# A change to a kernel

A Trainium2 kernel in raw Bass. Each change is traced through the code before it is run; then its result is given, and at the end why.

## The inputs

From the reference program:

~~~python
kernel_name = 'mk_sandwich_d1_jaxref_r8_b0f2b5'
~~~

The reference program's inputs, by name, type and shape:

~~~text
L0_attn_x: float32 [8, 256, 256]
L0_attn_Wq: float32 [256, 256]
L0_attn_Wk: float32 [256, 64]
L0_attn_Wv: float32 [256, 64]
L0_attn_Wo: float32 [256, 256]
L0_attn_b_out: float32 [256]
L0_ffn_w_router: float32 [8, 256]
L0_ffn_wg: float32 [8, 640, 256]
L0_ffn_wu: float32 [8, 640, 256]
L0_ffn_wd: float32 [8, 256, 640]
L0_ffn_sg: float32 [2, 640, 256]
L0_ffn_su: float32 [2, 640, 256]
L0_ffn_sd: float32 [2, 256, 640]
~~~

## The kernel

This version passes the check below. Parts that the changes do not touch are left out, as marked.

~~~python
from contextlib import ExitStack
import concourse.bass as bass
from concourse import mybir
F32 = mybir.dt.float32
F32R = mybir.dt.float32r
BF16 = mybir.dt.bfloat16
U32 = mybir.dt.uint32
ALU = mybir.AluOpType
ACT = mybir.ActivationFunctionType
AXX = mybir.AxisListType.X
P = 128
NB = 8
NT = 16
# ... lines 14 to 27 left out
LAST = len(CHUNKS)
# ... lines 29 to 34 left out
START = -18
LAG = 16
EARLY = 55
JOIN = 64
# ... lines 39 to 60 stand in the diff
    return [c[0] for c in CHUNKS].index(q)
def narrow(c):
    return DENSE <= c < LAST and UNITS[sequence(c) - 1][1] == 1
def wide_of(c):
# ... lines 65 to 69 left out
def splits():
    at, first = [0], {}
# ... lines 72 to 76 left out
    for q in range(1, NK + 2):
        for m in range(IC):
            use = first.get((q, m), LAST + m)
            w = max([n for n in range(min(use, LAST)) if at[n] <= at[min(use, LAST)] - AHEAD] + [DENSE - 2])
# ... lines 81 to 83 left out
            out.setdefault(c, []).append((q, m))
    return out
def plan():
    out = []
# ... lines 88 to 94 stand in the diff
                for what, at in stages.items():
# ... lines 96 to 101 stand in the diff
        for o in ORDER.split():
            if o == "2" and 0 <= n < 64:
                out.append(("pass2", n))
            if o == "x" and 0 <= n < 64:
                out.append(("exp", n))
            if o == "a":
                out.extend(("early", k) for k in firsts)
            if o == "d":
                out.extend(("tops", k) for k in firsts)
            if o == "b":
                out.extend(("late", k) for k in firsts)
            if o == "l":
                out.extend(("lates", k) for k in firsts)
            if o == "w" and 0 <= n - 2 < 64:
                out.append(("weigh", n - 2))
            if o == "W" and 0 <= n - 2 < 64 and n % 2:
# ... lines 118 to 129 stand in the diff
                        out.append(("neg", k // 4, 0))
                        halves.append([k // 4, 1])
            if o in ("m1", "m2", "m3"):
                for h in halves[:1]:
                    if h[1] == int(o[1]):
                        out.append(("neg", h[0], h[1]))
# ... lines 136 to 154 left out
    for c in range(NC + 4):
# ... lines 156 to 191 left out
        if c < NC + 1:
# ... lines 193 to 195 left out
            out.extend(("o_stats", i) for i in done)
        elif c == NC + 1:
            for t in range(4):
                out.append(("last", LAST4 + t))
            out.extend(("finish", LAST4 + t) for t in range(4))
    return out
def banks(stages):
    use, after, lates, pair, count, ring, crossed = {}, {}, {}, {}, [0] * 8, [3, 4, 5, 6], 0
# ... lines 204 to 210 stand in the diff
            for m in range(n):
                ring.remove(b + m)
                ring.append(b + m)
            if n == 2:
# ... lines 215 to 229 left out
        elif s[0] in ("rank", "token", "xt", "cross"):
# ... lines 231 to 239 left out
class Waits:
    def __init__(self, eng):
        self.eng, self.known = eng, {}
    def wait_ge(self, sem, value):
        if value > self.known.get(sem, 0):
            self.eng.wait_ge(sem, value)
            self.known[sem] = value
def build(nc, x, xt, wqkv, wo, bout, wr, wsh, wa, wb, wc, rope, cf32, cbf, crf, out):
    ctx = ExitStack()
    with ctx:
        def sem(name):
            return ctx.enter_context(nc.semaphore(name))
        def sb(name, shape, dt, stack=ctx):
            return stack.enter_context(nc.sbuf_tensor(name, shape, dt))
        PS = ctx.enter_context(nc.psum_tensor("PS", [P, 4096], F32))
        def bank(b, lo=0, hi=512):
            return PS[:, 512 * b + lo:512 * b + hi]
# ... lines 257 to 268 left out
        CF = sb("CF", [P, 512], F32)
        identf = CF[:, 0:128]
# ... lines 271 to 277 left out
        CR = sb("CR", [P, 256], BF16)
        ES = sb("ES", [P, NT, NE], F32)
        CMB = sb("CMB", [P, NT, NE], F32)
# ... lines 281 to 288 stand in the diff
        BB = sb("BB", [1, 3, 256], BF16, behind)
        BR = sb("BR", [1, 2, 256], F32, behind)
        B3 = sb("B3", [P, 256], BF16, behind)
        ones3 = sb("ones3", [P, 128], BF16, behind)
        EW = sb("EW", [P, NT, 2 * NE], F32, behind)
        behind.close()
# ... lines 295 to 297 left out
        def ab(name, shape, dt):
            return sb(name, shape, dt, att)
        QC = ab("QC", [P, 2, 32, 64], BF16)
        KC = ab("KC", [P, 2, NG, 2, 64], BF16)
        WQ = ab("WQ", [P, 2, 384], F32)
        ROPE = ab("ROPE", [P, 2, 16], F32)
        mean = ab("mean", [P, P], F32)
        RQ = ab("RQ", [P, 2, 384], F32)
        RA = ab("RA", [P, 2, 320], F32)
        RB = ab("RB", [P, 2, 320], F32)
        RR = ab("RR", [P, 2, 320], F32)
# ... lines 309 to 317 stand in the diff
        NBF = ab("NBF", [P, 2, 48], BF16)
        PF = ab("PF", [P, 3, 1536], F32)
        CB = ab("CB", [P, 166], BF16)
# ... lines 321 to 330 left out
        early = ExitStack()
# ... lines 332 to 336 left out
        late = ExitStack()
# ... lines 338 to 342 left out
        SG = sb("SG", [P, 3, 128], F32)
# ... lines 344 to 364 left out
        WIDX = sb("WIDX", [P, NK], U32)
        XG = sb("XG", [P, 2, 2, 256], F32)
        XGH = sb("XGH", [P, 2, 512], F32R)
# ... lines 368 to 379 stand in the diff
        d_sh = [sem(f"d_sh{k}") for k in range(3)]
        d_xn, d_xg, d_ys = ([sem(f"{n}{k}") for k in range(2)] for n in ("d_xn", "d_xg", "d_ys"))
        d_yg = [sem(f"d_yg{i}") for i in range(NT)]
        picked = [sem(f"picked{k}") for k in range(2)]
        dn4, l_acc = sem("dn4"), sem("l_acc")
# ... lines 385 to 391 stand in the diff
        o_st, o_mv, o_ve, o_rs, o_n, o_y = (sem(n) for n in ("o_st", "o_mv", "o_ve", "o_rs", "o_n", "o_y"))
        r_a, r_r = sem("r_a"), sem("r_r")
        q_1, q_2, q_3, q_4 = (sem(f"q_{k}") for k in range(1, 5))
        k_1, k_2, k_3, k_4, k_5 = (sem(f"k_{k}") for k in range(1, 6))
        v_1 = sem("v_1")
        n_0, n_1, n_2, n_3 = (sem(f"n_{k}") for k in range(4))
        right0, top0, laid, n_m, scored, expd, pv, sums, zeroed, ev = (sem(n) for n in ("right0", "top0", "laid", "n_m", "scored", "expd", "pv", "sums", "zeroed", "ev"))
        wrs, w_hi, w_lo, h_hi, h_lo, dn, rt, x_hi, ymix = (
            sem(n) for n in ("wrs", "w_hi", "w_lo", "h_hi", "h_lo", "dn", "rt", "x_hi", "ymix"))
        silu, rs_, w_idx, lay = sem("silu"), sem("slots"), sem("w_idx"), sem("lay")
        stages = plan()
        use, after, lates = banks(stages)
# ... lines 404 to 410 stand in the diff
                    KC[:, T, :, :, :].rearrange("p h u (s d) -> p h u s d", d=8))
        def dense(c):
            return not DENSE <= c < LAST
        def both(c, src):
            n = wide_of(c)
            if narrow(c):
                o = src[:, 0:2 * n].rearrange("p (i m f) -> p i m f", m=2, f=128)
# ... lines 418 to 423 left out
        def mixed(e, c):
            if 0 <= c:
                b, k = use["up", c, 1] if dense(c) else use["up", c]
                e.wait_ge(free[b], k)
# ... lines 428 to 435 left out
        def read(e, key):
            if key in use:
                b, k = use[key]
                e.wait_ge(free[b], k)
        def made(e, key):
            if key in use:
                b, k = use[key]
                e.wait_ge(full[b], k)
        block = ctx.enter_context(nc.Block())
        @block.tensor
        def _(eng):
            e = Waits(eng)
            def mm(o, l, r, start, stop=True):
                return eng.matmul(o, l, r, start=start, stop=stop, skip_group_check=True)
            def take(key):
                b, k = use[key]
                e.wait_ge(free[b], k - 1)
                e.wait_ge(n_m, after.get(key, 0))
                return b
            def half_turn(key, src, idn):
                c = take(key)
                for k in range(2):
                    t = eng.transpose(bank(c, 128 * k, 128 * k + 128), src[:, 128 * k:128 * k + 128], idn)
                t.then_inc(full[c], 1)
# ... lines 460 to 464 left out
            def tops(k, c, a):
                for j in range(2):
                    at = 256 * j + 128 * a
                    t = mm(bank(c, at, at + 128), heads(k, a, 0, 128)[:, j, :], side(k, a, 0, 128), False)
                return t
            def turned(n):
# ... lines 471 to 477 left out
            def early(k):
# ... lines 479 to 485 left out
            def pass2(n):
                for a in range(2):
                    e.wait_ge(d_nm[a], 16 * (n // 4 + 1))
# ... lines 489 to 493 left out
                mm(v[:, 0, :, :], side(n, 0, 128, 256), heads(n, 0, 128, 256), True).then_inc(right0, 1)
# ... lines 495 to 497 left out
                mm(o[0], side(n, 0, 0, 128), heads(n, 0, 0, 256), True).then_inc(scored, 1)
                e.wait_ge(right0, n + 1)
                mm(v[:, 1, :, :], side(n, 1, 128, 256), heads(n, 1, 128, 256), False).then_inc(scored, 1)
# ... lines 501 to 503 left out
            def late(k):
                c, f0, f1, m = lates[k]
                cs = (c, c + 1)
                e.wait_ge(free[c], f0)
                e.wait_ge(free[c + 1], f1)
# ... lines 509 to 516 left out
            def weigh(n):
# ... lines 518 to 521 left out
                if m == 0:
                    e.wait_ge(ev, h)
                for kb in range(2):
                    for r in range(4):
                        j, a = r // 2, r % 2
# ... lines 527 to 533 stand in the diff
                q, ic, n = CHUNKS[c]
                hi, lo = WH[q % 2], WL[q % 2]
                if c < 2:
                    e.wait_ge(expd, 64)
                e.wait_ge(w_lo, IC * q + ic + n)
                if dense(c):
# ... lines 540 to 542 left out
                    for m in range(2):
                        o = bank(take(("up", c, m)))
                        k6 = 0
                        for k in range(2):
                            at = 768 * ic + 256 * k + 128 * m
# ... lines 548 to 552 left out
                        t.then_inc(full[use["up", c, m][0]], 1)
# ... lines 554 to 567 left out
                else:
                    for m in range(2):
                        o = bank(b, 256 * m, 256 * m + 256)
                        k6 = 0
                        for k in range(2):
                            at = 768 * ic + 256 * k + 128 * m
# ... lines 574 to 585 left out
            def down(c):
# ... lines 587 to 591 left out
                for k in range(parts):
                    b = 4 + k // 2 if dense(c) else 4 + q % 2
                    lies = 0 if narrow(c) else k % 2
                    at = 768 * (ic + k) + 512 if narrow(c) else 768 * ic + 512
# ... lines 596 to 623 left out
            def turn_block(k):
# ... lines 625 to 627 left out
                for q in range(n):
                    for h in range(2):
                        at = 128 * n * h + 128 * q
                        t = eng.transpose(bank(c, at, at + 128), XG[:, k % 2, q, 128 * h:128 * h + 128], identf)
                t.then_inc(full[c], 1)
            for s in stages:
                what, i = s[0], s[1]
                if what == "mean":
                    e.wait_ge(zero, 1)
                    e.wait_ge(d_wq, 16)
                    c = take(s)
                    for k in range(2):
                        t = mm(bank(c, 0, 384), mean[:, :], WQ[:, k, :], k == 0, k == 1)
                    t.then_inc(full[c], 1)
# ... lines 642 to 648 stand in the diff
                    t.then_inc(full[c], 1)
                elif what == "early":
                    early(i)
                elif what == "late":
                    late(i)
                elif what == "turn":
# ... lines 655 to 657 left out
                    for T in range(2):
                        t = eng.transpose(o[0:48, 128 * T:128 * T + 128], NBF[:, T, :], ident)
                    t.then_inc(full[c], 1)
                elif what == "pass2":
# ... lines 662 to 687 stand in the diff
                    e.wait_ge(wrs, 2)
                    c = take(s)
                    for k in range(2):
                        for a in (XH, XL):
                            t = mm(bank(c, 0, 16), a[:, k, 128 * i:128 * i + 128], WRX[:, k, :, :].rearrange("p a e -> p (a e)"),
# ... lines 693 to 700 left out
                elif what == "ring" and s[1][0] == 6:
                    e.wait_ge(ev, 32)
# ... lines 703 to 709 left out
        def _(eng):
            e = Waits(eng)
            eng.dma_start(WQ[:, :, :], wqkv.rearrange("(k p) n -> p k n", p=P)).then_inc(d_wq, 16)
            eng.dma_start(CF[:, :], cf32).then_inc(d_cf, 16)
            def copy(o, i):
                return eng.activation(o, i, ACT.Copy)
# ... lines 716 to 722 stand in the diff
                    made(e, ("f_qkv", i))
                    e.wait_ge(f_rs, i + 1)
                    e.wait_ge(r_a, i - 1)
                    e.wait_ge(v_1, i - 1)
                    eng.activation(RQ[:, i % 2, :], bank(c, 0, 384), ACT.Copy, scale=RS[:, i:i + 1]).then_inc(free[c], 1)
                elif what == "k_first":
                    T, r, vb, v, R, Rt, Q, K = parts_of(i)
                    e.wait_ge(r_r, i + 1)
                    e.wait_ge(zero, 5)
                    e.wait_ge(d_k[T], 16 * (i // 2))
                    copy(K[:, :, 0, 1:6:2, :], R[:, 32:40, :].unsqueeze(2).broadcast_to([P, 8, 3, 8])).then_inc(k_1, 1)
                elif what == "k_third":
                    T, r, vb, v, R, Rt, Q, K = parts_of(i)
                    e.wait_ge(k_2, i + 1)
                    copy(K[:, :, 0, 2:5:2, :], Rt[:, 32:40, :].unsqueeze(2).broadcast_to([P, 8, 2, 8])).then_inc(k_3, 1)
                elif what == "k_twice":
                    T = i % 2
                    e.wait_ge(k_5, i + 1)
                    copy(KC[:, T, :, 1, 0:48], KC[:, T, :, 0, 0:48]).then_inc(k_4, 1)
                elif what == "turned":
                    made(e, ("turn", i))
                    for a in range(2):
                        e.wait_ge(d_nm[a], 16 * (i - 1))
                    copy(NMT[:, i % 2, :], bank(c, 0, 128).bitcast(BF16)[0:48, :]).then_inc(free[c], 1)
                elif what == "exp":
                    e.wait_ge(scored, 2 * i + 2)
                    e.wait_ge(pv, i - 2)
                    eng.activation(PF[:, i % 3, :], PS[:, 0:1536], ACT.Exp, scale=SCALE).then_inc(expd, 1)
# ... lines 751 to 762 stand in the diff
                    e.wait_ge(d_xn[i % 2], 16 * (i // 2))
                    copy(YY[:, i % 2, :], bank(c, 0, 256)).then_inc(b_y, 1)
                    eng.activation(bank(c, 0, 256), bank(c, 0, 256), ACT.Square, accum_out=BN[:, 16 + i, 0:1]).then_inc(free[c], 1)
                elif what == "b_norm2":
                    e.wait_ge(c_nb, i + 1)
                    eng.activation(YY[:, i % 2, :], X1[:, i, :], ACT.Identity, bias=BN[:, 16 + i, 1:2], scale=RS[:, 32 + i:33 + i]).then_inc(c_x2, 1)
                elif what == "b_high":
# ... lines 770 to 772 left out
                elif what == "b_kept":
                    made(e, ("b_route", i))
                    copy(EW[:, i, :], bank(c, 0, 16)).then_inc(free[c], 1)
                elif what == "split":
# ... lines 777 to 788 left out
                    copy(WH[q % 2][:, 768 * m:768 * m + 768], RAW[raw_of(q)][:, 768 * m:768 * m + 768]).then_inc(w_hi, 1)
                elif what == "up":
# ... lines 791 to 795 left out
                    eng.activation(ss, both(i, bank(b))[0], ACT.Silu).then_inc(free[b] if dense(i) else silu, 1)
                elif what == "hh":
                    n = wide_of(i)
                    e.wait_ge(dn, i - 3)
                    if narrow(i):
                        made(e, ("cross", i))
                        copy(HH[:, i % 4, 0:n], bank(use["cross", i][0], 0, n)).then_inc(h_hi, 1)
                    else:
                        mixed(e, i)
                        copy(HH[:, i % 4, 0:n], HF[:, i % 2, 0:n]).then_inc(h_hi, 1)
                elif what == "xt":
# ... lines 807 to 810 left out
                    copy(XGH[:, i % 2, 0:n], bank(c, 0, n)).then_inc(x_hi, 1)
                elif what == "down" and not dense(i) and ends(i):
# ... lines 813 to 818 left out
                    copy(YO[:, q % 2, 0:n, :].rearrange("p q d -> p (q d)"), bank(b, 0, 256 * n)).then_inc(free[b], 1)
# ... lines 820 to 825 left out
        def _(eng):
# ... lines 827 to 829 left out
            def rope_part(i):
                T, r, vb, v, R, Rt, Q, K = parts_of(i)
# ... lines 832 to 839 left out
                eng.tensor_tensor(rb[:, :, 1, :], qk[:, :, 0, :], S[:, :, 1, :], ALU.mult).then_inc(r_a, 1)
            def first(i):
                T, r, vb, v, R, Rt, Q, K = parts_of(i)
# ... lines 843 to 845 left out
                e.wait_ge(zero, 5)
                e.wait_ge(d_q[T], 16 * (i // 2))
                eng.tensor_copy(Q[:, :, 0:3, :], R[:, 0:32, :].unsqueeze(2).broadcast_to([P, 32, 3, 8])).then_inc(q_1, 1)
            def second(i):
                T, r, vb, v, R, Rt, Q, K = parts_of(i)
# ... lines 851 to 853 left out
                eng.tensor_tensor(Rt[:, 32:40, :], R[:, 32:40, :], K[:, :, 0, 1, :], ALU.subtract).then_inc(k_2, 1)
            def third(i):
                T, r, vb, v, R, Rt, Q, K = parts_of(i)
                e.wait_ge(q_2, i + 1)
                eng.tensor_copy(Q[:, :, 3:5, :], Rt[:, 0:32, :].unsqueeze(2).broadcast_to([P, 32, 2, 8])).then_inc(q_3, 1)
                e.wait_ge(q_3, i + 1)
                eng.tensor_tensor(Q[:, :, 5, :], Rt[:, 0:32, :], Q[:, :, 3, :], ALU.subtract).then_inc(q_4, 1)
            def fourth(i):
                T, r, vb, v, R, Rt, Q, K = parts_of(i)
                e.wait_ge(k_3, i + 1)
                eng.tensor_tensor(K[:, :, 0, 0, :], Rt[:, 32:40, :], K[:, :, 0, 2, :], ALU.subtract).then_inc(k_5, 1)
            def maxima(k, part):
# ... lines 866 to 868 left out
                if part == 0:
                    c = use["early", k][0]
                    made(e, ("early", k))
                    eng.tensor_reduce(o, bank(c).rearrange("p (h t) -> p h t", t=128), AXX, ALU.max, negate=True).then_inc(free[c], 1)
                else:
                    c = lates[k][0]
# ... lines 875 to 891 stand in the diff
                    src = BO if k == 2 else WO[:, k, :]
                    eng.bn_stats(BN[:, 48 + k, :], src[:, :]).then_inc(wo_s, 1)
                    e.wait_ge(wo_s, 2 * k + 1)
                    eng.bn_aggr(MV[:, 48 + k, :], BN[:, 48 + k, :]).then_inc(wo_s, 1)
                    e.wait_ge(wo_s, 2 * k + 2)
                    eng.tensor_scalar(src[:, :], src[:, :], MV[:, 48 + k, 0:1], None, ALU.subtract, ALU.bypass).then_inc(wo_c, 1)
# ... lines 898 to 913 left out
            def pick(part, k):
# ... lines 915 to 917 left out
                sg, s1, s2 = SG[:, 0, w], SG[:, 1, w], SG[:, 2, w]
# ... lines 919 to 947 left out
            def places():
# ... lines 949 to 951 left out
                eng.scalar_tensor_tensor(out=CUM[:, :, :], in0=BASE[:, :, :], scalar=1.0 / 256, in1=NBK[:, :, :], op0=ALU.mult, op1=ALU.add).then_inc(lay, 1)
                eng.tensor_scalar(BACK1[:, 0, :], NBK[:, 0, :], 256.0, None, ALU.mult, ALU.bypass)
                eng.tensor_scalar(BACK1[:, 1, :], BASE[:, 1, :], 0.5, None, ALU.mult, ALU.bypass).then_inc(lay, 1)
                eng.tensor_tensor(SL[:, :, :], rank, BASE[:, 0, :].unsqueeze(1).broadcast_to([P, NT, NE]), ALU.add)
                e.wait_ge(lay, 3)
                eng.tensor_scalar(FST[:, 0:1], CUM[:, 0, 7:8], 2.0, float(SUB - NE), ALU.mult, ALU.max).then_inc(lay, 1)
                eng.tensor_tensor(EQ[:, :, :], rank, BACK1[:, 0, :].unsqueeze(1).broadcast_to([P, NT, NE]), ALU.is_ge).then_inc(free[c], 1)
                eng.scalar_tensor_tensor(out=BACK1[:, 2, :], in0=CUM[:, 0, :], scalar=-256.0, in1=BACK1[:, 1, :], op0=ALU.mult, op1=ALU.add).then_inc(lay, 1)
                e.wait_ge(lay, 4)
                eng.tensor_scalar(FST[:, 1:2], FST[:, 0:1], 128.0, None, ALU.mult, ALU.bypass).then_inc(lay, 1)
# ... lines 962 to 971 left out
            def choose(k):
# ... lines 973 to 1030 left out
                elif k == 13:
                    eng.tensor_tensor(GE[:, :, :, :], units.rearrange("p (w k) -> p w k", w=2).unsqueeze(3).broadcast_to([P, 2, NK, NE]),
                                      CUM[:, :, :].unsqueeze(2).broadcast_to([P, 2, NK, NE]), ALU.is_ge)
                    eng.tensor_tensor(EQ[:, :, :], EQ[:, :, :], CMB[:, :, :], ALU.mult).then_inc(rt, 1)
# ... lines 1035 to 1037 left out
                    eng.scalar_tensor_tensor(out=EB[:, 0, :], in0=EB[:, 0, :], scalar=NE - 0.5, in1=EB[:, 0, :], op0=ALU.is_lt, op1=ALU.mult).then_inc(rs_, 1)
# ... lines 1039 to 1041 left out
                    eng.tensor_scalar(EB[:, 0, :], EB[:, 0, :], float(NE - 1), float(P), ALU.min, ALU.mult).then_inc(rs_, 1)
# ... lines 1043 to 1046 left out
                elif k == 20:
                    c = use["token", 0][0]
                    made(e, ("token", 0))
                    eng.tensor_copy(IDS[:, :], bank(c, 0, 2 * SUB)).then_inc(free[c], 1)
                    e.wait_ge(free[c], use["token", 0][1])
# ... lines 1052 to 1059 left out
            def up(c):
# ... lines 1061 to 1072 left out
                eng.tensor_tensor(hf, ss, both(c, bank(b))[1], ALU.mult).then_inc(free[b], 1)
            def combine(c):
                tg = (c if c < DENSE else c - LAST) // IC
                e.wait_ge(dn, c + 1)
                for q in range(4):
# ... lines 1078 to 1085 left out
                    if q % 2:
                        t.then_inc(free[b], 1)
            def mix(i):
                tg, q = i // 4, i % 4
                b, k = use["down", IC * tg, 4 + q // 2]
                e.wait_ge(free[b], k)
                e.wait_ge(rt, 23)
                e.wait_ge(d_yg[i], 32)
                for k in range(2):
                    e.wait_ge(ymix, 2 * i + k)
                    eng.scalar_tensor_tensor(out=ACC[:, i, :], in0=YG[:, i % (NT - 1), k, :], scalar=WAB[:, k, i:i + 1], in1=ACC[:, i, :],
                                             op0=ALU.mult, op1=ALU.add).then_inc(ymix, 1)
            for s in stages:
                what, i = s[0], s[1]
                if what == "mean":
                    c = use[s][0]
                    made(e, s)
# ... lines 1103 to 1109 stand in the diff
                    eng.bn_aggr(MV[:, i, :], BN[:, i, :]).then_inc(f_mv, 1)
                elif what == "f_rope":
                    rope_part(i)
                elif what == "f_first":
                    first(i)
                elif what == "f_second":
                    second(i)
                elif what == "f_third":
                    third(i)
                elif what == "f_fourth":
                    fourth(i)
                elif what == "tops":
# ... lines 1122 to 1129 stand in the diff
                    eng.scalar_tensor_tensor(out=X1[:, i, :], in0=YY[:, i % 2, :], scalar=RS[:, 16 + i:17 + i], in1=X1[:, i, :],
                                             op0=ALU.mult, op1=ALU.add).then_inc(b_x1, 1)
                elif what == "b_stats2":
                    e.wait_ge(b_x1, i + 1)
                    eng.bn_stats(BN[:, 32 + i, :], X1[:, i, :]).then_inc(c_st, 1)
                elif what == "b_dev2":
                    e.wait_ge(c_st, i + 1)
                    eng.bn_aggr(MV[:, 32 + i, :], BN[:, 32 + i, :]).then_inc(c_mv, 1)
                elif what == "b_low":
                    c, k = use["b_turn2", i]
                    e.wait_ge(c_xh, i + 1)
                    eng.tensor_tensor(XL[:, :, 128 * i:128 * i + 128], bank(c, 0, 256).rearrange("p (k t) -> p k t", k=2),
                                      XH[:, :, 128 * i:128 * i + 128].bitcast(F32), ALU.subtract).then_inc(free[c], 1)
# ... lines 1143 to 1155 left out
                elif what == "hl":
                    n = wide_of(i)
                    e.wait_ge(h_hi, i + 1)
                    if narrow(i):
                        c = use["cross", i][0]
                        eng.tensor_tensor(HL[:, i % 4, 0:n], bank(c, 0, n), HH[:, i % 4, 0:n].bitcast(F32), ALU.subtract).then_inc(free[c], 1)
                    else:
                        eng.tensor_tensor(HL[:, i % 4, 0:n], HF[:, i % 2, 0:n], HH[:, i % 4, 0:n].bitcast(F32), ALU.subtract).then_inc(h_lo, 1)
                elif what == "xt":
# ... lines 1165 to 1167 left out
                    eng.tensor_tensor(XGL[:, i % 2, 0:n], bank(c, 0, n), XGH[:, i % 2, 0:n].bitcast(F32), ALU.subtract).then_inc(free[c], 1)
# ... lines 1169 to 1173 left out
                elif what == "o_stats":
                    q = i % 4
                    b, k = use["down", LAST + IC * (i // 4), 4 + q // 2]
                    e.wait_ge(free[b], k)
# ... lines 1178 to 1200 left out
        def _(eng):
            e = Waits(eng)
            eng.memset(mean[:, :], 1.0 / 256).then_inc(zero, 1)
            eng.memset(mhalf[:, :], -0.5)
            eng.memset(QC[:, :, :, 48:64], 0.0).then_inc(zero, 1)
            eng.memset(KC[:, :, :, :, 48:64], 0.0).then_inc(zero, 1)
            e.wait_ge(zero, 3)
            eng.memset(KC[:, :, :, :, 48:51], 1.0)
            e.wait_ge(d_cb, 16)
            for T in range(2):
                own = slice(51 + 3 * T, 54 + 3 * T)
                eng.tensor_copy(QC[:, T, :, own], CB[:, 160:163].unsqueeze(1).broadcast_to([P, 32, 3]))
                t = eng.tensor_copy(KC[:, T, :, :, own], CB[:, 163:166].unsqueeze(1).unsqueeze(2).broadcast_to([P, NG, 2, 3]))
# ... lines 1214 to 1220 stand in the diff
            e.wait_ge(zero, 8)
            eng.memset(ones3[0:3, :], 1.0).then_inc(zero, 1)
            e.wait_ge(zero, 9)
            def deviation(i, ve, rs, k):
# ... lines 1225 to 1227 left out
            def neg(m, part):
                src = NM[:, m % 2, :, :].rearrange("p t (i a) -> p t a i", a=2)
                nb = NBF[:, :, :].rearrange("p t (a s i) -> p t a s i", a=2, s=3)
                nr = NR[:, :, :].rearrange("p t (a i) -> p t a i", a=2)
                if part == 0:
# ... lines 1233 to 1236 left out
                    eng.tensor_copy(nb[:, :, :, 0, :], src).then_inc(n_0, 1)
                elif part == 1:
                    e.wait_ge(n_0, m + 1)
                    eng.tensor_tensor(nr, src, nb[:, :, :, 0, :], ALU.subtract).then_inc(n_1, 1)
# ... lines 1241 to 1280 left out
            for s in stages:
# ... lines 1282 to 1289 left out
                elif what == "f_rope":
                    T, r, vb, v, R, Rt, Q, K = parts_of(i)
# ... lines 1292 to 1294 left out
                elif what == "b_dev":
                    read(e, ("b_out", i))
                    eng.tensor_scalar(VE[:, 16 + i:17 + i], BN[:, 16 + i, 0:1], 1.0 / 256, EPS, ALU.mult, ALU.add).then_inc(b_ve, 1)
                    e.wait_ge(b_ve, i + 1)
                    eng.tensor_tensor(RS[:, 16 + i:17 + i], VE[:, 16 + i:17 + i], mhalf[:, :], ALU.pow).then_inc(b_rs, 1)
                elif what == "b_dev2":
# ... lines 1301 to 1303 left out
                    eng.tensor_scalar(BN[:, 16 + i, 1:2], MV[:, 32 + i, 0:1], RS[:, 32 + i:33 + i], -1.0, ALU.mult, ALU.mult).then_inc(c_nb, 1)
# ... lines 1305 to 1326 left out
                    eng.tensor_tensor(X1[:, i, :], X1[:, i, :], ACC[:, i, :], ALU.add).then_inc(o_y, 1)
        @block.sync
        def _(eng):
# ... lines 1330 to 1339 stand in the diff
            eng.dma_start(CB[:, :].bitcast(mybir.dt.uint16), cbf).then_inc(d_cb, 16)
            load_xt(1)
            load_x(1)
            def constants():
                eng.dma_start(WO[:, :, :], wo.rearrange("(k p) n -> p k n", p=P)).then_inc(d_wo, 16)
# ... lines 1345 to 1352 left out
            for s in stages:
# ... lines 1354 to 1360 left out
                elif what == "k":
# ... lines 1362 to 1366 left out
                    if T and b < NB - 2:
                        load_xt(b + 2)
                        load_x(b + 2)
                    if i == 1:
# ... lines 1371 to 1376 stand in the diff
                    for a in range(2):
                        eng.dma_start(QT[64 * a + 48:64 * a + 51, b % 3, 8 * h:8 * h + 8, :],
                                      NMT[24 * a:24 * a + 24, i % 2, :]).then_inc(d_nm[a], 16)
                elif what == "prepare" and i == 4:
                    e.wait_ge(wo_c, 7)
                    e.wait_ge(zero, 8)
# ... lines 1383 to 1387 left out
                elif what == "down" and not dense(i) and ends(i):
# ... lines 1389 to 1391 left out
                    e.wait_ge(free[b], k)
# ... lines 1393 to 1424 left out
def kernel(L0_attn_x, L0_attn_Wq, L0_attn_Wk, L0_attn_Wv, L0_attn_Wo, L0_attn_b_out, L0_ffn_w_router,
# ... lines 1426 to 1455 left out
    for name, a in data.items():
        a = np.ascontiguousarray(a)
        arrays["in_" + name] = a
        args.append(nc.dram_tensor("in_" + name, a.shape, mybir.dt.from_np(a.dtype), kind="ExternalInput").ap())
    args.append(nc.dram_tensor("out_0", (2048, 256), F32, kind="ExternalOutput").ap())
# ... lines 1461 to 1463 left out
~~~

## The check

Each version is built for the chip and then run in the instruction-level simulator with its race detector on. The run must end, and the outputs must be finite and agree with the reference within bounds. A version can fail by a data race, a semaphore race, a deadlock, NaN or inf, wrong values, a read of memory that it has not written, or a refusal by the build. The simulator fills memory that was never written with NaN and refuses most reads of bytes that still belong to an earlier tile.

## Change 1, to the kernel above

~~~diff
--- before.py
+++ after.py
@@ -39,22 +39,23 @@
 LAST4 = NT - 4
 SCALE = 8 ** -0.5
 NEVER = -1e30
-FRONT = {"f_stats": -94, "f_dev": -93, "f_qkv": -78, "f_taken": -79, "f_rope": -74, "f_first": -69, "f_second": -67, "f_third":
-         -63, "k_first": -67, "k_third": -64, "f_fourth": -61, "k_twice": -59, "q": -59, "k": -57}
-FRONT0 = {"f_stats": -102, "f_dev": -93, "f_qkv": -79, "f_taken": -79, "f_rope": -80, "f_first": -73, "f_second": -72,
-          "f_third": -67, "k_first": -71, "k_third": -68, "f_fourth": -65, "k_twice": -63, "q": -67, "k": -67}
-FRONT1 = {"f_stats": -98, "f_dev": -96, "f_qkv": -78, "f_taken": -79, "f_rope": -79, "f_first": -79, "f_second": -73, "f_third":
-          -69, "k_first": -73, "k_third": -70, "f_fourth": -67, "k_twice": -65, "q": -61, "k": -60}
-BACK = {"b_turn": 47, "b_turned": 45, "b_out": 53, "b_taken": 53, "b_dev": 55, "b_add": 57, "b_stats2": 61, "b_dev2": 63,
-        "b_norm2": 65, "b_turn2": 70, "b_high": 70, "b_low": 68, "b_route": 75, "b_kept": 75}
-ORDER = "a 2 x b d l s0 s1 m0 s2 w v W V t m1 m2 m3 s3 T"
+FRONT = {"f_stats": -101, "f_dev": -97, "f_qkv": -77, "f_taken": -77,
+         "f_rope": -75, "f_first": -69, "f_second": -67, "f_third": -65, "k_first": -69, "k_third": -66, "f_fourth": -63, "k_twice": -61, "q": -58, "k": -57}
+FRONT0 = {"f_stats": -101, "f_dev": -97, "f_qkv": -77, "f_taken": -77,
+         "f_rope": -75, "f_first": -69, "f_second": -67, "f_third": -65, "k_first": -69, "k_third": -66, "f_fourth": -63, "k_twice": -61, "q": -58, "k": -57}
+FRONT1 = {"f_stats": -101, "f_dev": -97, "f_qkv": -77, "f_taken": -77,
+         "f_rope": -75, "f_first": -69, "f_second": -67, "f_third": -65, "k_first": -69, "k_third": -66, "f_fourth": -63, "k_twice": -61, "q": -58, "k": -57}
+BACK = {"b_out": 60, "b_taken": 60, "b_dev": 62, "b_add": 67, "b_stats2": 67,
+        "b_dev2": 67, "b_norm2": 72, "b_turn2": 77, "b_high": 77, "b_low": 79, "b_route": 82, "b_kept": 82}
+TURN = {"fetch": 27, "invert": 32, "store": 33, "spread": 36, "divide": 40}
+ORDER = "a 2 x s0 d s1 b l s2 v m0 t T w W m1 m2 m3 s3"
 PICKS = ((0, 14), (14, 2))
-TAILS = (3, 2, 1, 2, 2, 3, 1, 1, 3, 3, 1, 2, 1, 3)
-RANK, TOKEN, ROWS0 = 11, 18, 19.0
-PICK = {3: [(0, 0)], 4: [(0, 1)], 5: [(0, 2), (0, 3), (0, 4)], 6: [(0, 5), (0, 6)], 7: [(0, 7), (0, 8)], 8: [(0, 9), (1, 0), (1,
-        1)], 9: [(1, 2), (1, 3), (1, 4), (1, 5), (1, 6), (1, 7), (1, 8), (1, 9)]}
-CHOOSE = {9: [0], 10: [1, 2, 3, 4, 5, 6, 7], 11: [8], 12: [9, 10, 11, 12], 13: [13, 14], 14: [15], 15: [16, 17, 18], 16: [19],
-          17: [20], 18: [21, 22]}
+TAILS = (2,) * 14
+RANK, TOKEN, ROWS0 = 10, 17, 19.5
+PICK = {4: [(0, k) for k in range(5)], 5: [(0, 5), (0, 6)], 6: [(0, 7), (0, 8)], 7: [(0, 9)],
+        8: [(1, k) for k in range(10)]}
+CHOOSE = {9: (0, 1, 2), 11: (3, 4, 5, 6, 7, 8, 9), 12: (10, 11, 12), 13: (13, 14, 15), 14: (16, 17), 15: (18, 19),
+          17: (20,), 18: (21, 22)}
 def sequence(c):
     return CHUNKS[c][0]
 def first_of(q):
@@ -88,7 +89,7 @@
     ahead = {}
     for n in range(64):
         ahead.setdefault(n - min(LEAD, LEAD + n // 2), []).append(n)
-    halves, turns, turned, pairs, divided = [], [], [], [], []
+    halves, turns, turned, pairs = [], [], [], []
     def sides(n):
         for b in range(NB):
             for stages, lag in (((FRONT0, FRONT1)[b] if b < 2 else FRONT, LAG), (BACK, 16)):
@@ -96,6 +97,9 @@
                     for T in range(2):
                         if n == max(32 * b + at + lag * T, 4 * START):
                             out.append((what, 2 * b + T))
+        for what, at in TURN.items():
+            if (n - at) % 16 == 0 and 0 <= (n - at) // 16 < NT:
+                out.append((what, (n - at) // 16))
     out.append(("mean", 0))
     def step(n):
         firsts = ahead.get(n, [])
@@ -118,12 +122,8 @@
                 out.append(("weighed", (n - 2) // 2))
                 pairs.append((n - 2) // 2)
             if o == "v":
-                out.extend(("back", k) for k in pairs)
-                divided.extend(pairs)
+                out.extend(("moved", k) for k in pairs)
                 pairs.clear()
-            if o == "V":
-                out.extend(("divide", k) for k in divided)
-                divided.clear()
             if o == "m0":
                 for k in firsts:
                     if k % 4 == 3:
@@ -204,7 +204,7 @@
     for s in stages:
         if s[0] == "ring":
             ring = list(s[1])
-        elif s[0] in ("mean", "f_qkv", "early", "late", "turn", "back", "b_turn", "b_out", "b_turn2", "b_route"):
+        elif s[0] in ("mean", "f_qkv", "early", "late", "turn", "b_out", "b_turn2", "b_route"):
             n = 2 if s[0] == "late" else 1
             b = min((b for b in ring if b + n - 1 in ring), key=lambda b: max(ring.index(b + m) for m in range(n)))
             wide = max(pair.get(b + m, 0) for m in range(n))
@@ -281,8 +281,8 @@
         WRF = sb("WRF", [P, 16], F32)
         WRX = sb("WRX", [P, 2, 2, 8], F32R)
         behind = ExitStack()
-        CTX = sb("CTX", [P, 2, 2, 256], F32, behind)
-        CTT = sb("CTT", [P, 2, 256], F32, behind)
+        CV = sb("CV", [P, 2, 2, 256], F32, behind)
+        CS = sb("CS", [P, 2, 256], F32, behind)
         YY = sb("YY", [P, 2, 256], F32, behind)
         BO = sb("BO", [P, 256], F32, behind)
         WO = sb("WO", [P, 2, 256], F32, behind)
@@ -309,9 +309,9 @@
         RT = ab("RT", [P, 2, 320], F32)
         QT = ab("QT", [P, 3, 16, 256], BF16)
         KT = ab("KT", [P, 3, NG, 256], BF16)
-        VZ = ab("VZ", [P, 4, 2, 4, 96], F32)
+        VZ = ab("VZ", [P, 4, 2, 4, 64], F32)
         YC = ab("YC", [P, 2, 256], F32)
-        RC = ab("RC", [P, 2, 8], F32)
+        RC = ab("RC", [P, 2, 32], F32)
         NMT = ab("NMT", [48, 2, 256], BF16)
         NM = ab("NM", [P, 2, 2, 16], F32)
         NR = ab("NR", [P, 2, 16], F32)
@@ -368,12 +368,15 @@
         XGL = sb("XGL", [P, 2, 512], F32R)
         YO = sb("YO", [P, 2, 2, 256], F32)
         XN2 = nc.dram_tensor("xn2", (NT * P, 256), F32, kind="Internal").ap()
+        YD = nc.dram_tensor("yd", (2, 2, P, 256), F32, kind="Internal").ap()
+        RD = nc.dram_tensor("rd", (2, P, 32), F32, kind="Internal").ap()
         YS = nc.dram_tensor("ys", (SUB * P, 256), F32, kind="Internal").ap()
         full = [sem(f"full{b}") for b in range(8)]
         free = [sem(f"free{b}") for b in range(8)]
-        d_x = [sem(f"d_x{b}") for b in range(NB)]
+        d_x = [sem(f"d_x{b}") for b in range(4)]
         d_q, d_k = ([sem(f"d_{n}{T}") for T in range(2)] for n in "qk")
-        d_nm = [sem(f"d_nm{a}") for a in range(2)]
+        d_nm, d_yd, d_cv, d_rc, d_rd, d_cs = ([sem(f"{n}{a}") for a in range(2)] for n in ("d_nm", "d_yd", "d_cv", "d_rc", "d_rd", "d_cs"))
+        divided = sem("divided")
         d_cf, d_wq, d_rp, d_cb, d_wo, d_bo, d_wr, d_cr, d_out = (
             sem(n) for n in ("d_cf", "d_wq", "d_rp", "d_cb", "d_wo", "d_bo", "d_wr", "d_cr", "d_out"))
         d_raw = [[sem(f"d_raw{r}{k}") for k in range(3)] for r in range(2)]
@@ -385,7 +388,7 @@
         zero = sem("zero")
         wo_s, wo_c, d_b3 = sem("wo_s"), sem("wo_c"), sem("d_b3")
         f_st, f_mv, f_ve, f_rs = (sem(n) for n in ("f_st", "f_mv", "f_ve", "f_rs"))
-        d_xt = [sem(f"d_xt{b}") for b in range(NB)]
+        d_xt = [sem(f"d_xt{b}") for b in range(4)]
         centred = sem("centred")
         b_y, b_ve, b_rs, b_x1 = (sem(n) for n in ("b_y", "b_ve", "b_rs", "b_x1"))
         c_st, c_mv, c_ve, c_rs, c_x2, c_xh, c_nb = (sem(n) for n in ("c_st", "c_mv", "c_ve", "c_rs", "c_x2", "c_xh", "c_nb"))
@@ -404,7 +407,7 @@
         def parts_of(i):
             T = i % 2
             r = RQ[:, T, :]
-            return (T, r, VZ[:, (i // 2) % 4, T, :, :].rearrange("p a (m x) -> p a m x", x=48), r[:, 320:384].rearrange("p (a m d) -> p a m d", m=2, d=8),
+            return (T, r, VZ[:, (i // 2) % 4, T, :, :].rearrange("p a (m x) -> p a m x", x=32), r[:, 320:384].rearrange("p (a m d) -> p a m d", m=2, d=8),
                     RR[:, i % 2, :].rearrange("p (h d) -> p h d", d=8),
                     RT[:, i % 2, :].rearrange("p (h d) -> p h d", d=8),
                     QC[:, T, :, :].rearrange("p h (s d) -> p h s d", d=8),
@@ -527,7 +530,7 @@
                         at = 1024 + 256 * a + 128 * j if kb else 512 * a + 256 * j
                         n_q = 128 if kb else 256
                         o = PS[32 * r:32 * r + 32, 512 * 7 + 128 * kb:512 * 7 + 256]
-                        t = mm(o, VZ[:, b % 4, kb, g // 2, 32 * m:32 * m + 32], PF[:, n % 3, at:at + n_q],
+                        t = mm(o, VZ[:, b % 4, kb, g // 2, 16 * m:16 * m + 32], PF[:, n % 3, at:at + n_q],
                                m + kb == 0, m == 1 and kb == 1)
                 t.then_inc(pv, 1)
             def up(c):
@@ -642,7 +645,7 @@
                 elif what == "f_qkv":
                     e.wait_ge(centred, 1)
                     read(e, ("mean", 0))
-                    e.wait_ge(d_xt[i // 2], 16)
+                    e.wait_ge(d_xt[i // 2 % 4], 16 * (i // 8 + 1))
                     c = take(s)
                     for k in range(2):
                         t = mm(bank(c, 0, 384), XT[:, k, 128 * i:128 * i + 128], WQ[:, k, :], k == 0, k == 1)
@@ -662,26 +665,19 @@
                     pass2(i)
                 elif what == "weigh":
                     weigh(i)
-                elif what == "back":
-                    e.wait_ge(ev, i + 1)
-                    e.wait_ge(d_cf, 16)
-                    half_turn(s, YC[:, i % 2, :], identf)
-                elif what == "b_turn":
-                    for k in range(4):
-                        read(e, ("back", 4 * (i // 2) + k))
-                    half_turn(s, CTX[:, i // 2 % 2, i % 2, :], identf)
                 elif what == "b_out":
-                    read(e, ("b_turn", i))
+                    e.wait_ge(divided, 2 * (i // 2) + 2)
                     e.wait_ge(wo_c, 2)
                     e.wait_ge(d_b3, 48)
                     e.wait_ge(zero, 9)
                     c = take(s)
                     mm(bank(c, 0, 256), ones3[:, :], B3[:, :], True, False)
                     for k in range(2):
-                        t = mm(bank(c, 0, 256), CTT[:, i % 2, 128 * k:128 * k + 128], WO[:, k, :], False, k == 1)
+                        t = mm(bank(c, 0, 256), CV[:, i // 2 % 2, k, 128 * (i % 2):128 * (i % 2) + 128], WO[:, k, :], False, k == 1)
                     t.then_inc(full[c], 1)
                 elif what == "b_turn2":
                     e.wait_ge(c_x2, i + 1)
+                    e.wait_ge(d_cf, 16)
                     half_turn(s, YY[:, i % 2, :], identf)
                 elif what == "b_route":
                     read(e, ("b_turn2", i))
@@ -716,7 +712,7 @@
             for s in stages:
                 what, i = s[0], s[1]
                 made_by = {"f_taken": "f_qkv", "turned": "turn",
-                           "b_turned": "b_turn", "b_taken": "b_out", "b_high": "b_turn2", "b_kept": "b_route", "xt": "xt"}.get(what)
+                           "b_taken": "b_out", "b_high": "b_turn2", "b_kept": "b_route", "xt": "xt"}.get(what)
                 if made_by:
                     c, k = use[made_by, i]
                 if what == "f_taken":
@@ -751,12 +747,8 @@
                 elif what == "weighed":
                     h = i
                     e.wait_ge(pv, 2 * h + 2)
-                    made(e, ("back", h - 2))
+                    e.wait_ge(d_yd[h % 2], 16 * (h // 2))
                     copy(YC[:, h % 2, :], bank(7, 0, 256)).then_inc(ev, 1)
-                elif what == "b_turned":
-                    made(e, ("b_turn", i))
-                    made(e, ("b_out", i - 2))
-                    copy(CTT[:, i % 2, :], bank(c, 0, 256)).then_inc(free[c], 1)
                 elif what == "b_taken":
                     made(e, ("b_out", i))
                     made(e, ("b_turn2", i - 2))
@@ -875,17 +867,6 @@
                     e.wait_ge(laid, 2 * k + 2)
                     eng.tensor_reduce(o.rearrange("p (j a) -> p a j", a=2), bank(c, 0, 1024).rearrange("p (a j t) -> p a j t", a=2, j=2),
                                       AXX, ALU.max, negate=True).then_inc(n_m, 1)
-            def divide(k):
-                b, a = k // 4, k % 4
-                c = use["back", k][0]
-                src = bank(c, 0, 256).rearrange("p (t h x) -> p t h x", t=2, x=16)
-                made(e, ("back", k))
-                read(e, ("back", k - 1))
-                eng.reciprocal(RC[:, :, :], src[:, :, :, 8]).then_inc(sums, 1)
-                made(e, ("b_turn", 2 * b - 3))
-                e.wait_ge(sums, k + 1)
-                eng.tensor_tensor(CTX[:, b % 2, :, 64 * a:64 * a + 64].rearrange("p t (h d) -> p t h d", d=8), src[:, :, :, 0:8],
-                                  RC[:, :, :].unsqueeze(3).broadcast_to([P, 2, 8, 8]), ALU.mult).then_inc(free[c], 1)
             def prepare(k):
                 if k < 3:
                     e.wait_ge(d_bo if k == 2 else d_wo, 16)
@@ -1103,7 +1084,7 @@
                     for k in range(2):
                         eng.tensor_tensor(WQ[:, k, :], WQ[:, k, :], bank(c, 0, 384), ALU.subtract).then_inc((centred, free[c])[k], 1)
                 elif what == "f_stats":
-                    e.wait_ge(d_x[i // 2], 16)
+                    e.wait_ge(d_x[i // 2 % 4], 16 * (i // 8 + 1))
                     eng.bn_stats(BN[:, i, :], X1[:, i, :]).then_inc(f_st, 1)
                 elif what == "f_dev":
                     e.wait_ge(f_st, i + 1)
@@ -1122,8 +1103,14 @@
                     maxima(i, 0)
                 elif what == "lates":
                     maxima(i, 1)
+                elif what == "invert":
+                    e.wait_ge(d_rc[i % 2], 16 * (i // 2 + 1))
+                    eng.reciprocal(RC[:, i % 2, :], RC[:, i % 2, :]).then_inc(sums, 1)
                 elif what == "divide":
-                    divide(i)
+                    e.wait_ge(d_cs[i % 2], 16 * (i // 2 + 1))
+                    e.wait_ge(d_cv[i % 2], 16 * (i // 2 + 1))
+                    v = CV[:, i // 2 % 2, i % 2, :]
+                    eng.tensor_tensor(v, v, CS[:, i % 2, :], ALU.mult).then_inc(divided, 1)
                 elif what == "b_add":
                     e.wait_ge(b_rs, i + 1)
                     e.wait_ge(b_y, i + 1)
@@ -1214,7 +1201,7 @@
             t.then_inc(zero, 1)
             eng.memset(VZ[:, :, :, :, :], 0.0).then_inc(zero, 1)
             e.wait_ge(zero, 5)
-            eng.memset(VZ[:, :, :, :, :].rearrange("p b k a (m x) -> p (b k a m) x", x=48)[:, :, 8:9], 1.0).then_inc(zero, 1)
+            eng.memset(VZ[:, :, :, :, :].rearrange("p b k a (m x) -> p (b k a m) x", x=32)[:, :, 8:9], 1.0).then_inc(zero, 1)
             e.wait_ge(zero, 6)
             eng.memset(ones3[:, :], 0.0).then_inc(zero, 1)
             eng.memset(B3[:, :], 0.0).then_inc(zero, 1)
@@ -1330,10 +1317,10 @@
             e = Waits(eng)
             def load_x(b):
                 eng.dma_start(X1[:, 2 * b:2 * b + 2, :],
-                              x[256 * b:256 * b + 256, :].rearrange("(t p) d -> p t d", p=P)).then_inc(d_x[b], 16)
+                              x[256 * b:256 * b + 256, :].rearrange("(t p) d -> p t d", p=P)).then_inc(d_x[b % 4], 16)
             def load_xt(b):
                 eng.dma_start(XT[:, :, 256 * b:256 * b + 256],
-                              xt[:, 256 * b:256 * b + 256].rearrange("(k p) t -> p k t", p=P)).then_inc(d_xt[b], 16)
+                              xt[:, 256 * b:256 * b + 256].rearrange("(k p) t -> p k t", p=P)).then_inc(d_xt[b % 4], 16)
             load_xt(0)
             load_x(0)
             eng.dma_start(ROPE[:, :, :], rope).then_inc(d_rp, 16)
@@ -1371,6 +1358,28 @@
                         constants()
                     elif i == 5:
                         shared(0, 0)
+                elif what == "moved":
+                    K, h = i // 2, i % 2
+                    e.wait_ge(ev, i + 1)
+                    for d in (d_cv, d_rc):
+                        e.wait_ge(d[K % 2], 16 * (K // 2))
+                    eng.dma_start(YD[K % 2, h], YC[:, h, :]).then_inc(d_yd[h], 16)
+                elif what == "fetch":
+                    rows = YD[i % 2].rearrange("h (g x) t -> (h g) x t", x=16)
+                    for d in d_yd:
+                        e.wait_ge(d, 16 * (i + 1))
+                    e.wait_ge(d_rd[i % 2], 16 * (i // 2))
+                    eng.dma_start(RC[:, i % 2, :], rows[:, 8, :].rearrange("h (c t) -> h c t", c=8)).then_inc(d_rc[i % 2], 16)
+                    made(e, ("b_out", 2 * (i // 2) - 3))
+                    eng.dma_start(CV[:, i // 2 % 2, i % 2, :], rows[:, 0:8, :]).then_inc(d_cv[i % 2], 16)
+                elif what == "store":
+                    e.wait_ge(sums, i + 1)
+                    e.wait_ge(d_cs[i % 2], 16 * (i // 2))
+                    eng.dma_start(RD[i % 2], RC[:, i % 2, :]).then_inc(d_rd[i % 2], 16)
+                elif what == "spread":
+                    e.wait_ge(d_rd[i % 2], 16 * (i // 2 + 1))
+                    e.wait_ge(divided, i - 1)
+                    eng.dma_start(CS[:, i % 2, :], RD[i % 2].rearrange("(h c) t -> h (c t)", c=8).unsqueeze(1).broadcast_to([16, 8, 256])).then_inc(d_cs[i % 2], 16)
                 elif what == "turned":
                     b, h = i // 2, i % 2
                     read(e, ("turn", i))
~~~

### Trace

**Step 1. The hunks in order.**
- Schedule tables: new `FRONT*`, `BACK`, `TURN`, `ORDER`, `TAILS`, `RANK`, `TOKEN`, `PICK`, `CHOOSE`.
- `plan`: emits the `TURN` stages for K = 0..15; "v" emits `moved`; "V" goes.
- `banks`: `back` and `b_turn` no longer take PSUM banks.
- `CTX`/`CTT` become `CV`/`CS` at equal size; `VZ` last dimension 96 to 64; `RC` 8 to 32.
- DRAM `YD`, `RD`; `d_x` and `d_xt` shrink to 4; `d_yd, d_cv, d_rc, d_rd, d_cs` (two each) and `divided` are new.
- `parts_of`, `weigh` and the ones memset follow the new `VZ` stride.
- PE: `back` and `b_turn` go, `b_out` reads `CV`, `b_turn2` gains `d_cf`.
- ACT: `weighed` waits on `d_yd`; `b_turned` goes.
- DVE: `invert` and a new `divide`. Sync: `moved`, `fetch`, `store`, `spread`.

**Step 2. VZ stride.** With x=32, v lies in columns 0–7 and 32–39 and the ones in 8 and 40. Slice `16 * m:16 * m + 32` gives 0–31 for m=0 and 16–47 for m=1. The second puts v at rows 16–23 and one at 24, with zeros at 0–15. The old x=48 layout sliced at 32m gave the same rows. The PSUM row is therefore 32r+16m+x, eight groups of 16, and the group sum is at x=8.

**Step 3. Does the DRAM turn give the right features?** `YD[K % 2, h]` receives [128,256]. `rows` is [16,16,256] with head index 8h+g. `rows[:, 0:8, :]` into `CV` puts head·8+d on the partition, that is 64h+8g+d, inside half K%2. The old target was `64 * a` + 8·head + d with a = i%4, which agrees. `b_out` takes `CV[:, i // 2 % 2, k, 128 * (i % 2):...]`, a [128 features, 128 tokens] stationary operand against `WO[:, k, :]`. It matches.

The sums: `rows[:, 8, :]` as [16,8,32] fills 128×32, partition 8·head+c. `RD` read as `(h c) t -> h (c t)` restores 256 tokens per head, and the broadcast over 8 gives partition 8·head+d. Unequal DMA shapes with equal counts already occur in the `QT` from `NMT` copy. The destinations keep partitions in dim 0, and a DMA source may repeat, as the Trainium skill's DMA page states.

**Step 4. YC and YD reuse.** `weighed` h waits `d_yd[h % 2]` for `16 * (h // 2)`: h=0 none, h=2 sixteen, h=31 240. Those are the completions of `moved` 0 and, for h=31, fifteen odd ones up to 29. `moved` i waits `ev` i+1. It also waits `d_cv` and `d_rc[K % 2]` for 16·(K//2): at K=2 that is fetch 0, the last reader of `YD[0]`. `fetch` K waits both `d_yd` for 16(K+1). Could two DMAs on one of these semaphores be in flight together? `moved` 2 needs `ev` 3, and weighed 2 waits moved 0's full sixteen, so there is only one.

**Step 5. RC, RD, CS, CV.** Fetch 2 waits `d_rd[0]` 16, so store 0 has finished reading `RC[0]`; invert 0 preceded it through `sums`. Store 2 waits `d_cs[0]` 16, so spread 0 has read `RD[0]`. Spread 2 waits `divided` 1, so divide 0 has read `CS[0]`. Divide waits full counts of `d_cs` and `d_cv`. For batch b, fetch waits `("b_out", 2b-3)`, the last reader of the `CV` slot of b−2; b=0 and 1 give absent keys, rightly, as first uses. The DMA page says one queue does not order dependent DMAs; each chain here has a full-count wait. Each of `d_rc, d_cv, d_rd, d_cs` has its earlier increment waited for before the next issue.

**Step 6. Can the stage order deadlock?** `W` at n=3+2h emits weighed h; `moved` h follows at n=4+2h. Fetch K is at 27+16K, which is s3 of n=6+4K, after `moved` 2K+1 at that n (v stands before s3). For K=0 the others are invert 32, store 33, spread 36, divide 40; for K=15 they are 272, 273, 276, 280. `b_out` for b is at 60+32b, and divide 2b+1 at 56+32b. The fetch's b_out 2b−3 is at 32b+12, before 32b+27. Spread i's divide i−2 is at 16i+8, before 16i+36. Every wait points backwards in the shared list, so no cycle appears here.

**Step 7. Shared load semaphores.** `load_x(b + 2)` follows `k` of (b, T=1) at 32b−41; `f_stats` of 2b+4 is at 32b−37. Batch 4 increments `d_x[0]` a second time, after k(5). That lies behind the front chain of tiles 0 and 1, whose `f_stats` and `f_qkv` waited for 16. The second wait is `16 * (i // 8 + 1)`, 32 for i=8. It is met only by the right load.

**Step 8. Front and VZ times.** b=0 clamps to −72 and is emitted in table order, so `f_qkv` precedes `f_taken` and `f_rope`. A `VZ` slot is rewritten from 32b−75; the last weigh of b−4 is at n=8b−23, or 32b−92, earlier. The guard's own line is left out.

**Step 9. Removed waits.** `back` waited for `ev` and `d_cf`: `moved` now has the first and `b_turn2` the second. `YC`'s reader is now guarded by `d_yd`, and the `CTT` hazard goes with `CTT`. `b_turn` used to order PE behind divide; `b_out` now waits `divided` 2b+2. Bank 7 is still protected by `ev`. The "d" stage after s0 changes only DVE's position; `early` is before it.

**Step 10. Hidden dependencies.** `VZ` loses 4096 B and `RC` gains 192 B, so space is not at issue. The net gain is three semaphores. Buffers later laid over the attention space, and the waits on their first writers, are left out. `sums` now ends at 16 instead of 32; the printed waits on it fit. `rank` moves before choose 3–7, and its inputs are left out. None of these supplies a fault.

**Step 11. Weighing.** No printed line yields a fault. The riskiest access is the `CV` fetch over a slot that `b_out` still reads, closed by `made(e, ("b_out", 2 * (i // 2) - 3))`. The remaining risk is the retimed routing stages and overlaid memory in unprinted lines. The forecast is a pass.

Verdict before the run: it passes the check (chance of passing: 72 in 100).

### Result

The version passed the check.

## Why change 1 passed

A near version failed with a data race:

~~~text
RaceCondition: Single-core race (core 0)
READ(CF) without proper synchronization with prior op WRITE(CF) that updates d_cf to 16, but this READ only waited on d_cf >= 0. The prior op is SDMA packets on HWDGE queue of Activation (qActDynamicHW) engines 0,1,2,3,4,5,6,7,8,9,10,11,12,13,14,15 (#1 on engine 0).
Prior Instruction I-6404 : ACT DMACopy out=[dt.float32@CF_set:[[512, 128], [1, 512]]] in=[dt.float32@in_cf32_set:[[512, 128], [1, 512]]] queue=qActDynamicHW mode=Copy oob_is_err=True cce_op=AluOpType.bypass single_packet=False ant_dge_precooked=True  update:S[d_cf]+=16
[cut]
~~~

From that version to this one:

~~~diff
--- before.py
+++ after.py
@@ -678,4 +678,5 @@
                 elif what == "b_turn2":
                     e.wait_ge(c_x2, i + 1)
+                    e.wait_ge(d_cf, 16)
                     half_turn(s, YY[:, i % 2, :], identf)
                 elif what == "b_route":
~~~

The place where it could most easily have broken is a wait that went with a deleted block. PE's `back` held `e.wait_ge(d_cf, 16)` before transposing with `identf`, a slice of `CF` that ACT loads by `eng.dma_start(CF[:, :], cf32).then_inc(d_cf, 16)`. In the kernel before the change, that wait stood ahead of the later `identf` reads on PE, because `b_turn` also waited for `back`'s results.

The change deletes `back` and `b_turn`. Of the printed PE stages that use `identf`, `b_turn2` is then the earliest. Its `e.wait_ge(c_x2, i + 1)` covers ACT's write of `YY`, not its DMA into `CF`. ACT issued the DMA earlier on its own queue, but issue is not completion. The added `e.wait_ge(d_cf, 16)` restores the edge, and PE keeps it for later reads.

The near version differs by that one line. Its message reports `READ(CF)` that "only waited on d_cf >= 0" against the ACT DMACopy of `in_cf32_set`. The reader's id is cut; it is likely PE's transpose in `b_turn2`.

The rule comes from the message: the reader must be synchronized with the writer, here by PE's wait for the writer's count. The Trainium skill's DMA page agrees that only the full 16 means that all data has landed.

The new DRAM chain holds through its own waits: full DMA counts, for example `e.wait_ge(d_rd[i % 2], 16 * (i // 2 + 1))` before `RD` is spread, the counts `ev`, `sums` and `divided`, and PE's `full` count, through `made(e, ("b_out", 2 * (i // 2) - 3))`, before `CV` is refilled.

On a chip. No chip run of this version is shown, and a pass in the simulator leaves that open.

The trace in hindsight. The forecast was right. Step 9 decided it: listing the waits that left with `back`, it found `d_cf` again in `b_turn2`, which is exactly the line the near version lacks. Steps 4 and 5 closed the new DRAM and buffer reuse, and their counts (240 for h=31, 16 for fetch 2) recount correctly, as do the offsets in steps 6 to 8 and the three extra semaphores in step 10. Step 8 is loose in one place: of b=0 only the entries below −72 clamp (tile 0 from `f_stats` to `f_rope`, and tile 1's `f_stats` and `f_dev`), while tile 1's `f_qkv` stays at −61; the order that the step draws from it still holds. 

Steps 6 to 8 rest on the left-out `step` lines for how `s0` to `s3` map to the table offsets. Step 8 also leaves the `VZ` guard open, and step 10 the overlaid buffers and the inputs of `rank`. The pass settles these doubts for the simulator.

To carry over. When a change deletes the stage that first reads a DMA-loaded constant on an engine, find the next reader of that constant and check that it still comes behind a wait for the load's full semaphore count.
